# A change to a kernel

A Trainium2 kernel in Tile for eight cores. Each change is traced through the code before it is run; then its result is given, and at the end why.

## The inputs

From the reference program:

~~~python
kernel_name = 'mk_early_fusion_d1_tok_img1024_r4_a8685e'
~~~

The reference program's inputs, by name, type and shape, before any split over the cores:

~~~text
x: bfloat16 [8, 256, 64, 2]
txt: bfloat16 [8, 512, 256]
L0_tok_log_dt: bfloat16 [256]
L0_tok_inv_A_real: bfloat16 [256, 64]
L0_tok_A_imag: bfloat16 [256, 64]
L0_tok_B_ri: bfloat16 [256, 64, 2]
L0_attn_Wq: bfloat16 [256, 1024]
L0_attn_Wk: bfloat16 [256, 256]
L0_attn_Wv: bfloat16 [256, 256]
L0_attn_Wo: bfloat16 [1024, 256]
L0_ffn_Wr: bfloat16 [256, 8]
L0_ffn_br: bfloat16 [8]
L0_ffn_W1: bfloat16 [8, 256, 512]
L0_ffn_b1: bfloat16 [8, 512]
L0_ffn_W2: bfloat16 [8, 512, 256]
L0_ffn_b2: bfloat16 [8, 256]
~~~

## The kernel

This version passes the check below. Parts that the changes do not touch are left out, as marked.

~~~python
import contextlib
import numpy as np
import concourse.bass as bass
import concourse.tile as tile
from concourse import mybir
from concourse.libnrt import PhysicalAddress, logical_to_physical_core_id
from concourse.replica_groups import get_dma_mask_from_physical
F32 = mybir.dt.float32
I32 = mybir.dt.int32
F16 = mybir.dt.float16
BF16 = mybir.dt.bfloat16
ACT = mybir.ActivationFunctionType
ALU = mybir.AluOpType
GROUPS = [list(range(8))]
EPS = 1e-5
NTXT = 512
NTOK = 256
L = 768
def input_shard_spec():
    c = ("core_a", "core_b", "hbm")
    return {
        "x": (None, c, None, None),
        "txt": (c, None, None),
        "L0_tok_log_dt": (c,),
        "L0_tok_inv_A_real": (c, None),
        "L0_tok_A_imag": (c, None),
        "L0_tok_B_ri": (c, None, None),
    }
def rope_table():
    inv = 1.0 / 10000.0 ** (np.arange(0, 64, 2, dtype=np.float64) / 64)
    f = np.arange(L, dtype=np.float64)[None, :] * inv[:, None]
    cos, sin = np.cos(f), np.sin(f)
    c64 = np.concatenate([cos, cos], 0)
    s64 = np.concatenate([-sin, sin], 0)
    return np.stack([np.tile(t, (2, 1)) for t in (c64, s64, -s64)], 1).astype(np.float16)
NS = 15
def routing_tables():
    tri = np.triu(np.ones((128, 128)), 1).astype(np.float16)
    rows = np.zeros((128, 104), np.float32)
    rows[:, 0:4] = 128.0 * np.arange(4)
    rows[:, 4:68] = np.tril(np.ones((8, 8)), -1).reshape(-1)
    rows[:, 68:84] = np.arange(16)
    rows[0:8, 84:92] = np.eye(8)
    rows[:, 92:96] = np.arange(512).reshape(4, 128).T
    rows[:, 96:104] = 16 + np.arange(1024).reshape(4, 2, 128).transpose(2, 1, 0).reshape(128, 8)
    tri = np.concatenate([tri, np.tile(np.arange(128, dtype=np.float16), (128, 1))], 1)
    return tri, rows
def kernel(tc, ins, outs):
    nc = tc.nc
    out = outs[0]
    PS = bass.MemoryType.PSUM
    pe, dve, act, pool = nc.tensor, nc.vector, nc.scalar, nc.gpsimd
    cs_d = nc.inline_tensor(rope_table(), name="rope_cs")
    tri, rows = routing_tables()
    tri_d = nc.inline_tensor(tri, name="tri")
    rows_d = nc.inline_tensor(rows, name="rows")
    code_d = nc.inline_tensor(np.tile(7 - np.arange(16, dtype=np.int32) % 8, (128, 1)), name="code")
    tokens_in = nc.dram_tensor("tokens_in", [NTXT, 256], F16)
    pairs_out = nc.dram_tensor("pairs_out", [16 + 2 * NTXT, 256], F16)
    idb_d = nc.inline_tensor(np.eye(128, dtype=np.float32), name="ident_f32")
    with (
        tc.tile_pool(name="w", bufs=1) as wp,
        tc.tile_pool(name="wk", bufs=2) as wk,
        tc.tile_pool(name="pp", bufs=1) as pp,
        tc.tile_pool(name="sh", bufs=1) as sh_pool,
        tc.tile_pool(name="sh2", bufs=1) as sh2_pool,
        tc.tile_pool(name="ps_s", bufs=2, space=PS) as ps_s,
        tc.tile_pool(name="ps_o", bufs=2, space=PS) as ps_o,
        tc.tile_pool(name="ps_m", bufs=2, space=PS) as ps_m,
    ):
        act.preload_act_table_set("natural_log_exp_and_others")
        txt_sb = wp.tile([128, 4, 256], BF16, name="txt_sb")
        nc.sync.dma_start(txt_sb[:], ins["txt"][0].rearrange("(t p) d -> p t d", p=128))
        idf = wp.tile([128, 128], F32, name="idf")
        nc.scalar.dma_start(idf[:], idb_d[:])
        wqk = wp.tile([128, 2, 1280], BF16, name="wqk")
# ... lines 77 to 79 left out
        def load_wq(a):
            for s in range(2):
                for k in range(2):
                    nc.sync.dma_start(wq_dst[:, k, a, :, s, :], wq_src[:, k, a, s])
        load_wq(0)
        a32 = wp.tile([32, 2, 64], BF16, name="a32")
        b32 = wp.tile([32, 64, 2], BF16, name="b32")
        ldt = wp.tile([32, 1], BF16, name="ldt")
# ... lines 88 to 90 left out
        cs = wp.tile([128, 3, L], F16, name="cs")
        nc.sync.dma_start(cs[:], cs_d[:, :, :])
        nc.sync.dma_start(b32[:], ins["L0_tok_B_ri"][:, :, :])
        xs = wp.tile([128, 2, 64, 2], BF16, name="xs")
# ... lines 95 to 98 left out
        wv = wp.tile([128, 2, 256], BF16, name="wv")
        nc.sync.dma_start(wv[:], ins["L0_attn_Wv"][:, :].rearrange("(k p) n -> p k n", p=128))
        load_wq(1)
        wo = wp.tile([128, 8, 256], BF16, name="wo")
        wr = wp.tile([128, 2, 8], BF16, name="wr")
        br = wp.tile([128, 8], BF16, name="br")
        b1r = wp.tile([32, 128], BF16, name="b1r")
        b2s = wp.tile([128, 256], BF16, name="b2s")
        b1s = wp.tile([128, 512], BF16, name="b1s")
        wcat = wp.tile([128, 8, 2048], BF16, name="wcat")
        w1 = wcat[:, :, 0:1024].rearrange("p e (k n) -> p e k n", k=2)
        w2 = wcat[:, :, 1024:2048].rearrange("p e (k n) -> p e k n", k=4)
        tri_sb = wp.tile([128, 256], F16, name="tri_sb")
        ones = wp.tile([128, 128], F16, name="ones16")
        rows_sb = wp.tile([128, 104], F32, name="rows_sb")
        code = wp.tile([128, 16], I32, name="code_sb")
        for m in (b1s, b2s):
            pool.memset(m[:], 0.0)
        pool.memset(ones[:], 1.0)
        def late_loads():
            nc.sync.dma_start(wo[:], ins["L0_attn_Wo"][:, :].rearrange("(k p) n -> p k n", p=128))
            nc.sync.dma_start(wr[:], ins["L0_ffn_Wr"][:, :].rearrange("(k p) n -> p k n", p=128))
            nc.sync.dma_start(br[:], ins["L0_ffn_br"][:].partition_broadcast(128))
            nc.sync.dma_start(b1r[:], ins["L0_ffn_b1"][:, :].rearrange("e (f p) -> (e f) p", p=128))
            nc.sync.dma_start(b2s[0:8, :], ins["L0_ffn_b2"][:, :])
            nc.sync.dma_start(code[:], code_d[:, :])
        def load_experts():
            for name, k, c, n in [("L0_ffn_W1", i, 512 * i, 512) for i in range(2)] + [("L0_ffn_W2", i, 1024 + 256 * i, 256) for i in range(4)]:
                nc.sync.dma_start(wcat[:, :, c:c + n], ins[name][:, k * 128:(k + 1) * 128, :].rearrange("e p n -> p e n"))
# ... lines 128 to 132 left out
        idh = wp.tile([128, 128], F16, name="idh")
        dve.tensor_copy(idh[:], idf[:])
        idb = wp.tile([128, 128], BF16, name="idb")
        dve.tensor_copy(idb[:], idf[:])
        idf_ones = wp.tile([128, 1], F32, name="ones")
        dve.memset(idf_ones[:], 1.0)
        wsw = wp.tile([128, 2, 256], BF16, name="wsw")
        for kt in range(2):
            src = wqk[:, kt, 1024:1280].rearrange("p (h s d) -> p h s d", s=2, d=32)
            dst = wsw[:, kt, :].rearrange("p (h s d) -> p h s d", s=2, d=32)
            for s in range(2):
                dve.tensor_copy(dst[:, :, s, :], src[:, :, 1 - s, :])
        eps = wp.tile([128, 1], F32, name="eps")
        dve.memset(eps[:], EPS)
        xnT = wp.tile([128, 2, L], F16, name="xnT")
        qx = [wp.tile([128, 8, 2, 256], F16, name="qx%d" % i) for i in range(2)]
        kT = wp.tile([128, 2, 2, L], F16, name="kT")
        vt = wp.tile([128, 6, 4, 65], F16, name="vt")
        dve.memset(vt[:, :, :, 64:65], 1.0)
        xtok = wp.tile([128, 2, 256], F32, name="xtok")
        last = {}
        def copy(eng, dst, src):
            if eng is act:
                return act.activation(dst, src, ACT.Copy)
            return eng.tensor_copy(dst, src)
        def resid(t):
            return xtok[:, t, :] if t < 2 else txt_sb[:, t - 2, :]
        def layer_norm(srcs, dst, tag):
            n = len(srcs)
            mv = wk.tile([128, n, 2], F32, name="mv" + tag, tag="mv" + tag)
            for i, s in enumerate(srcs):
                st = wk.tile([128, 6], F32, name="st" + tag, tag="st")
                dve.bn_stats(st[:], s)
                dve.bn_aggr(mv[:, i, :], st[:])
            r = wk.tile([128, n], F32, name="rs" + tag, tag="rs" + tag)
            act.activation(r[:], mv[:, :, 1], ACT.Ln, bias=eps[:])
            act.activation(r[:], r[:], ACT.Exp, scale=-0.5)
            nb = wk.tile([128, n], F32, name="nb" + tag, tag="nb" + tag)
            dve.scalar_tensor_tensor(nb[:], mv[:, :, 0], -1.0, r[:], op0=ALU.mult, op1=ALU.mult)
            for i, s in enumerate(srcs):
                if i % 2 == 0:
                    last["act"] = act.activation(dst[:, i, :], s, ACT.Identity, scale=r[:, i:i + 1], bias=nb[:, i:i + 1])
                else:
                    last["dve"] = dve.tensor_scalar(dst[:, i, :], s, r[:, i:i + 1], nb[:, i:i + 1], op0=ALU.mult, op1=ALU.add)
        def transpose_x(xn, n, dstT, c0, eng):
            pt = ps_m.tile([128, 2, n, 128], F16, name="pt", tag="m")
            for i in range(n):
                for k in range(2):
                    pe.transpose(pt[:, k, i, :], xn[:, i, k * 128:(k + 1) * 128], idh[:])
            return copy(eng, dstT[:, :, c0:c0 + 128 * n], pt[:].rearrange("p k a b -> p k (a b)"))
        def project_k(kps, c0, n):
            m = len(kps)
            sh = [128, m, n]
            t = wk.tile([128, 2, m, n], F16, name="t_rope", tag="t_rope", bufs=2)
            for v in range(2):
                ps = ps_m.tile([128, m, n], F32, name="ps_k", tag="m")
                for i, kp in enumerate(kps):
                    w = wsw[:, :, kp * 128:(kp + 1) * 128] if v else wqk[:, :, 1024 + kp * 128:1024 + (kp + 1) * 128]
                    for k in range(2):
                        last["pe"] = pe.matmul(ps[:, i, :], w[:, k, :], xnT[:, k, c0:c0 + n], start=k == 0, stop=k == 1)
                dve.tensor_tensor(t[:, v], ps[:], cs[:, v:v + 1, c0:c0 + n].to_broadcast(sh), op=ALU.mult)
            for d0, s0, rows, s in ((0, 0, 64, 0), (64, 32, 32, 0), (96, 0, 32, 0), (0, 64, 64, 1), (64, 96, 32, 1), (96, 64, 32, 1)):
                src = t[s0:s0 + rows]
                dve.tensor_tensor(kT[d0:d0 + rows, kps[0]:kps[0] + m, s, c0:c0 + n], src[:, 0], src[:, 1], op=ALU.add)
        def after(engines, f):
            def step():
                with contextlib.ExitStack() as stack:
                    for e in engines:
                        stack.enter_context(tc.issue_after(last[e].ins))
                    f()
            return step
        def project_q(j, blk, eng):
            c0 = (256, 512, 0)[blk]
            ps = ps_m.tile([128, 2, 256], F32, name="ps_q", tag="m")
            for i in range(2):
                for k in range(2):
                    pe.matmul(ps[:, i, :], wqk[:, k, (j + i) * 128:(j + i + 1) * 128], xnT[:, k, c0:c0 + 256],
                              start=k == 0, stop=k == 1)
            qs = wk.tile([128, 2, 256], F16, name="qs", tag="qs")
            copy(act, qs[:], ps[:])
            for s in range(2):
                rows = slice(64 * s, 64 * s + 64)
                for v in range(2):
                    e = eng if s == v else dve
                    ins_ = e.tensor_tensor(
                        qx[blk % 2][64 * v:64 * v + 64, j:j + 2, s, :], qs[rows],
                        cs[rows, 2 * v:2 * v + 1, c0:c0 + 256].to_broadcast([64, 2, 256]), op=ALU.mult)
                    if e is dve:
                        last["dve"] = ins_
        def project_v(t, eng):
            ps = ps_m.tile([128, 256], F32, name="ps_v", tag="m")
            for k in range(2):
                pe.matmul(ps[:], xnT[:, k, t * 128:(t + 1) * 128], wv[:, k, :], start=k == 0, stop=k == 1)
            copy(eng, vt[:, t, :, 0:64], ps[:].rearrange("p (v d) -> p v d", v=4))
        halves = []
        def scores(j, kt, blk):
            if len(halves) == 0:
                two = pp.tile([128, 2, 2, 2, 256], BF16, name="p", tag="p", bufs=5)
                halves.extend([two[:, 1], two[:, 0]])
            p = halves.pop()
            ps = ps_s.tile([128, 2, 2, 256], F32, name="ps_s", tag="s")
            kp = j // 4
            for i in range(2):
                for s in range(2):
                    last["pe"] = pe.matmul(ps[:, s, i, :], kT[:, kp, s, (kt + i) * 128:(kt + i + 1) * 128],
                                           qx[blk % 2][:, j, s, :], start=True, stop=True)
            last["act"] = act.activation(p, ps[:], ACT.Exp, scale=0.125)
            return p
        rinv = wp.tile([128, 6, 16], F32, name="rinv")
        on_img = wp.tile([128, 2, 16, 64], F16, name="on_img")
        on_txt = wp.tile([128, 4, 16, 64], F16, name="on_txt")
        def on(t):
            return on_img[:, t:] if t < 2 else on_txt[:, t - 2:]
        part = sh2_pool.tile([128, 2, 8, 2, 2, 65], F32, name="part", offset=0)
        def weigh(j, pt):
            kp = j // 4
            po = ps_o.tile([128, 2, 2, 65], F32, name="po", tag="o")
# ... lines 250 to 259 left out
        def normalise(j, po, t0, eng):
            kp, g = divmod(j, 4)
            hv = rinv[:, t0:t0 + 2, 8 * kp:8 * kp + 8].rearrange("p t (s g) -> p s t g", g=4)[:, :, :, g]
            dve.reciprocal(hv, po[:, :, :, 64])
            ov = on(t0)[:, 0:2, 8 * kp:8 * kp + 8, :].rearrange("p t (s g) d -> p s t g d", g=4)[:, :, :, g, :]
            eng.tensor_tensor(ov, po[:, :, :, 0:64], hv.unsqueeze(3).to_broadcast([128, 2, 2, 64]), op=ALU.mult)
        h2 = wp.tile([128, 6, 256], F32, name="h2")
        def out_proj(t, eng=act, where=None):
            oT = out_proj_turn(t, eng, where)
            out_proj_sum(t, oT, where)
        def out_proj_turn(t, eng, where):
            p, tag = where or (ps_m, "m")
            pt = p.tile([128, 8, 128], F16, name="pt_o", tag=tag)
            flat = on(t)[:, 0].rearrange("p h d -> p (h d)")
            for i in range(8):
                pe.transpose(pt[:, i, :], flat[:, i * 128:(i + 1) * 128], idh[:])
            oT = wk.tile([128, 8, 128], F16, name="oT", tag="oT")
            copy(eng, oT[:], pt[:])
            return oT
        def out_proj_sum(t, oT, where):
            p, tag = where or (ps_m, "m")
            ph = p.tile([128, 256], F32, name="ps_h", tag=tag)
            for i in range(8):
                pe.matmul(ph[:], oT[:, i, :], wo[:, i, :], start=i == 0, stop=i == 7)
            dve.tensor_tensor(h2[:, t, :], ph[:], resid(t), op=ALU.add)
        for h in range(2):
            xn_txt = wk.tile([128, 2, 256], F16, name="xn_txt", tag="xn")
            layer_norm([txt_sb[:, 2 * h + i, :] for i in range(2)], xn_txt, "a")
            transpose_x(xn_txt, 2, xnT, NTOK + 256 * h, dve)
        project_k([0], NTOK, NTXT)
        project_q(0, 0, dve)
        for t in range(2, 6):
            project_v(t, act)
        z = wk.tile([128, 2, 16], F32, name="z", bufs=1)
        s2 = wk.tile([128, 4, 16], F32, name="s2", bufs=1)
        Bs = wk.tile([128, 2, 1, 16], F32, name="Bs", bufs=1)
        C = wk.tile([128, 2, 8, 16], F16, name="C", bufs=1)
        E = wk.tile([128, 2, 4, 16], F32, name="E", bufs=1)
        BE = wk.tile([128, 2, 4, 16], F16, name="BE", bufs=1)
        W = sh_pool.tile([128, 2, 33, 16], F32, name="W", offset=0)
        T = sh_pool.tile([128, 2, 16, 16], F32, name="cT", offset=4224)
        U = sh_pool.tile([128, 2, 16, 16], F32, name="cU", offset=6272)
        snd = sh_pool.tile([128, 8, 2, 32], F32, name="snd", offset=4224)
        rcv = sh_pool.tile([128, 8, 2, 32], F32, name="rcv", offset=6272)
        Tp = sh_pool.tile([128, 2, 8, 16], F32, name="cTp", offset=20608)
        Up = sh_pool.tile([128, 2, 8, 16], F32, name="cUp", offset=21632)
        W16 = sh_pool.tile([128, 2, 16, 64], F16, name="W16", offset=8320)
        V16 = sh_pool.tile([128, 2, 33, 16], F16, name="V16", offset=22656)
        T16 = sh_pool.tile([128, 2, 32, 16], F16, name="T16", offset=12416)
        U16 = sh_pool.tile([128, 2, 32, 16], F16, name="U16", offset=14464)
        G16 = sh_pool.tile([128, 2, 4, 8, 16], F16, name="G16", offset=16512)
        def cmul(eng, dr, di, a, b, shape):
            m = shape[2]
            ar = a.to_broadcast(shape)
            t, u = (T16, U16) if a.dtype == F16 else (T, U) if eng is dve else (Tp, Up)
            t, u = t[:, :, 0:m, :], u[:, :, 0:m, :]
            eng.tensor_tensor(t, ar, b[:, 0:1].to_broadcast(shape), op=ALU.mult)
            eng.tensor_tensor(u, ar, b[:, 1:2].to_broadcast(shape), op=ALU.mult)
            eng.tensor_tensor(dr, t[:, 0], u[:, 1], op=ALU.subtract)
            eng.tensor_tensor(di, t[:, 1], u[:, 0], op=ALU.add)
        def tok_inputs():
            pr = ps_o.tile([128, 5, 16], F32, name="pr", tag="o")
# ... lines 322 to 329 left out
            pc = ps_o.tile([128, 2, 2, 64], F32, name="pc", tag="o")
            idv = idb[:].rearrange("p (c h j) -> p c h j", c=4, h=2)
            for hh in range(2):
                for r in range(2):
                    for t in range(2):
                        pe.matmul(pc[hh * 64:hh * 64 + 64, r, t, :], xs[:, t, :, r], idv[:, :, hh, :], start=True, stop=True)
            prs = wk.tile([128, 5, 16], F32, name="prs", bufs=1)
            act.activation(prs[:, 0:2], pr[:, 0:2, :], ACT.Exp)
            act.activation(prs[:, 2:5], pr[:, 2:5, :], ACT.Copy)
            act.activation(C[:], pc[:].rearrange("p r t (c j) -> p r (t c) j", j=16), ACT.Copy)
            dve.tensor_copy(Bs[:, :, 0, :], prs[:, 3:5, :])
            dve.scalar_tensor_tensor(z[:, 0, :], prs[:, 1, :], -0.5, prs[:, 0, :], op0=ALU.mult, op1=ALU.mult)
            dve.scalar_tensor_tensor(z[:, 1, :], prs[:, 2, :], 0.5, prs[:, 0, :], op0=ALU.mult, op1=ALU.mult)
        def tok_mobius():
            zz = wk.tile([128, 2, 16], F32, name="zz", bufs=1)
            dve.tensor_tensor(zz[:], z[:], z[:], op=ALU.mult)
            dve.tensor_tensor(s2[:, 0, :], zz[:, 0, :], zz[:, 1, :], op=ALU.add)
            dve.tensor_scalar(s2[:, 3, :], s2[:, 0, :], -1.0, 1.0, op0=ALU.mult, op1=ALU.add)
            dve.scalar_tensor_tensor(s2[:, 1, :], z[:, 0, :], -2.0, s2[:, 0, :], op0=ALU.mult, op1=ALU.add)
            dve.tensor_scalar(s2[:, 1, :], s2[:, 1, :], 1.0, None, op0=ALU.add)
            dve.reciprocal(s2[:, 2, :], s2[:, 1, :])
            pool.memset(W[:, 0, 0, :], 1.0)
            pool.memset(W[:, 1, 0, :], 0.0)
            dve.tensor_tensor(W[:, 0, 1, :], s2[:, 3, :], s2[:, 2, :], op=ALU.mult)
            dve.scalar_tensor_tensor(W[:, 1, 1, :], z[:, 1, :], 2.0, s2[:, 2, :], op0=ALU.mult, op1=ALU.mult)
        def tok_powers(m):
            cmul(pool if m < 16 else dve, W[:, 0, m + 1:2 * m + 1, :], W[:, 1, m + 1:2 * m + 1, :],
                 W[:, :, 1:m + 1, :], W[:, :, m:m + 1, :], [128, 2, m, 16])
        def tok_late_powers():
            pool.tensor_copy(E[:, :, 0, :], W[:, :, 0, :])
            cmul(pool, E[:, 0, 1:2, :], E[:, 1, 1:2, :], W[:, :, 32:33, :], W[:, :, 32:33, :], [128, 2, 1, 16])
            cmul(pool, E[:, 0, 2:3, :], E[:, 1, 2:3, :], E[:, :, 1:2, :], E[:, :, 1:2, :], [128, 2, 1, 16])
            cmul(pool, E[:, 0, 3:4, :], E[:, 1, 3:4, :], E[:, :, 1:2, :], E[:, :, 2:3, :], [128, 2, 1, 16])
            cmul(pool, BE[:, 0], BE[:, 1], E[:], Bs[:], [128, 2, 4, 16])
        def tok_halves():
            act.activation(V16[:], W[:], ACT.Copy)
            for r in range(2):
                act.activation(W16[:, r, :, 0:33].rearrange("p j a -> p a j"), W[:, r], ACT.Copy)
        def tok_table():
            d = [W16[:, r, :, 33:64].rearrange("p j a -> p a j") for r in range(2)]
            cmul(dve, d[0], d[1], V16[:, :, 1:32, :], V16[:, :, 32:33, :], [128, 2, 31, 16])
        def tok_coeffs():
# ... lines 372 to 378 left out
            dve.tensor_tensor(u, c[1], be[1], op=ALU.mult)
            dve.tensor_tensor(G16[:, 0], t, u, op=ALU.subtract)
            dve.tensor_tensor(t2, c[0], be[1], op=ALU.mult)
            dve.tensor_tensor(u2, c[1], be[0], op=ALU.mult)
            dve.scalar_tensor_tensor(G16[:, 1], t2, -1.0, u2, op0=ALU.mult, op1=ALU.subtract)
        kps = []
        def tok_kernel(part):
            if not kps:
                kps.extend(p.tile([128, 16, 2, 8], F32, name="kps", tag=t) for p, t in ((ps_o, "o"), (ps_m, "m")))
            for j in range(4 * part, 4 * part + 4):
                for bh in range(2):
                    for r in range(2):
                        for hh in range(2):
                            h = slice(hh * 64, hh * 64 + 64)
                            rhs = G16[h, r, :, :, j].rearrange("p (k b) c -> p k b c", b=2)[:, :, bh, :]
                            pe.matmul(kps[hh][bh * 64:bh * 64 + 64, j], W16[h, r, j, :], rhs, start=r == 0, stop=r == 1)
        def tok_send():
            for hh in range(2):
                act.activation(snd[:, :, :, hh * 16:hh * 16 + 16].rearrange("p c k j -> p j k c"), kps[hh][:], ACT.Copy, scale=2.0)
            with tc.collective(replica_groups=GROUPS, shared_outs=[rcv[:]], sems=1) as cc:
                inc = cc.remote_dma_broadcast_einops(
                    rcv[:].rearrange("p c k h -> p c (k h)"), snd[:].rearrange("p c k h -> p c (k h)"),
                    remote_sem=cc.sems[0], rearrange="R P S F -> S P R F")
                cc.wait_inc(cc.sems[0], inc, acquire=[rcv[:]])
        b1T = wp.tile([128, 8, 4], F32, name="b1T")
        def ffn_setup():
            pb1 = ps_m.tile([128, 32], F32, name="pb1", tag="m")
            pe.matmul(pb1[:], b1r[:], idb[0:32, 0:32], start=True, stop=True)
            dve.tensor_copy(b1T[:].rearrange("p e f -> p (e f)"), pb1[:])
        x2T = wp.tile([128, 2, L], F16, name="x2T")
        gate = wp.tile([128, 6, 8], F32, name="gate")
        acc = h2
        def norm2(t0, nt, sparse=False, turn=True):
            xn = xn2[:, t0 - 2:t0] if sparse else wk.tile([128, 2, 256], F16, name="xn2", tag="xn2", bufs=1)
            layer_norm([h2[:, t0 + i, :] for i in range(nt)], xn, "c%d" % nt)
            if turn:
                transpose_x(xn, nt, x2T, t0 * 128, dve)
            return xn
        chosen = wp.tile([128, 2, 4, 8], F32, name="chosen")
        keep16 = wp.tile([128, 4, 8], F16, name="keep16")
        gate2 = wp.tile([128, 4, 2], F32, name="gate2")
        xn2 = wp.tile([128, 4, 256], F16, name="xn2s")
        def route(t0, nt, sparse=False):
            pl = ps_m.tile([128, 4, 8], F32, name="pl", tag="m")
            lg = wk.tile([128, 4, 8], F32, name="lg", tag="lg")
            m8 = wk.tile([128, 4, 8], F32, name="m8", tag="m8")
            for i in range(nt):
                for k in range(2):
                    pe.matmul(pl[:, i, :], x2T[:, k, (t0 + i) * 128:(t0 + i + 1) * 128], wr[:, k, :], start=k == 0, stop=k == 1)
            dve.tensor_tensor(lg[:, 0:nt], pl[:, 0:nt], br[:].unsqueeze(1).to_broadcast([128, nt, 8]), op=ALU.add)
            li = lg[:, 0:nt].rearrange("p t e -> p (t e)").bitcast(I32)
            dve.scalar_tensor_tensor(li, li, -8, code[:, 0:8 * nt], op0=ALU.bitwise_and, op1=ALU.bitwise_or)
# ... lines 431 to 433 left out
            if sparse:
# ... lines 435 to 439 left out
                g = gate2[:, i:i + nt]
                dve.tensor_tensor(g, top, m8[:, 0:nt, 0:1].to_broadcast([128, nt, 2]), op=ALU.subtract)
                act.activation(g, g, ACT.Exp)
                sm = wk.tile([128, 4], F32, name="sm", tag="sm")
                dve.reduce_sum(sm[:, 0:nt], g, axis=mybir.AxisListType.X)
                dve.reciprocal(sm[:, 0:nt], sm[:, 0:nt])
                dve.tensor_tensor(g, g, sm[:, 0:nt].unsqueeze(2).to_broadcast([128, nt, 2]), op=ALU.mult)
                return
            keep = wk.tile([128, 4, 8], F32, name="keep", tag="keep")
            ex = wk.tile([128, 4, 8], F32, name="ex", tag="ex")
            dve.tensor_tensor(keep[:, 0:nt], lg[:, 0:nt], m8[:, 0:nt, 1:2].to_broadcast(sh), op=ALU.is_ge)
            dve.tensor_tensor(ex[:, 0:nt], lg[:, 0:nt], m8[:, 0:nt, 0:1].to_broadcast(sh), op=ALU.subtract)
            act.activation(ex[:, 0:nt], ex[:, 0:nt], ACT.Exp)
            dve.tensor_tensor(ex[:, 0:nt], ex[:, 0:nt], keep[:, 0:nt], op=ALU.mult)
            sm = wk.tile([128, 4], F32, name="sm", tag="sm")
            dve.reduce_sum(sm[:, 0:nt], ex[:, 0:nt], axis=mybir.AxisListType.X)
            dve.reciprocal(sm[:, 0:nt], sm[:, 0:nt])
            dve.tensor_tensor(gate[:, t0:t0 + nt, :], ex[:, 0:nt], sm[:, 0:nt].unsqueeze(2).to_broadcast(sh), op=ALU.mult)
        def bias2(t0, nt, sparse=False):
            g16 = wk.tile([128, 4, 8], F16, name="g16", tag="g16")
            if sparse:
                for c in range(2):
                    dve.tensor_tensor(chosen[:, c], chosen[:, c], gate2[:, :, c:c + 1].to_broadcast([128, 4, 8]), op=ALU.mult)
                dve.tensor_tensor(g16[:], chosen[:, 0], chosen[:, 1], op=ALU.add)
            else:
                dve.tensor_copy(g16[:, 0:nt], gate[:, t0:t0 + nt, :])
            pg = ps_m.tile([8, 4, 128], F16, name="pg", tag="m")
            for i in range(nt):
                pe.transpose(pg[:, i, :], g16[:, i, :], idh[:])
            gT = wk.tile([8, 4, 128], F16, name="gT", tag="gT", bufs=1)
            dve.tensor_copy(gT[:, 0:nt], pg[:, 0:nt])
            return gT
        def bias2_add(t0, nt, gT):
            for i in range(0, nt, 2):
                pa = ps_m.tile([128, 2, 256], F32, name="pa", tag="m")
                for q in range(2):
                    pe.matmul(pa[:, q, :], gT[:, i + q, :], b2s[0:8, :], start=True, stop=True)
                dve.tensor_tensor(acc[:, t0 + i:t0 + i + 2, :], pa[:], h2[:, t0 + i:t0 + i + 2, :], op=ALU.add)
        res = wp.tile([128, 6, 256], BF16, name="res")
        def relu(eng, dst, src, b):
            if eng is act:
                act.activation(dst, src, ACT.Relu, bias=b)
            else:
                dve.tensor_scalar(dst, src, b, 0.0, op0=ALU.add, op1=ALU.max)
        def expert_in(e, t0, hT, engs, wide):
            if wide:
                pw = ps_s.tile([128, 4, 256], F32, name="pw", tag="s")
            for f2 in range(2):
                ph = pw[:, 2 * f2:2 * f2 + 2, :] if wide else ps_m.tile([128, 2, 256], F32, name="ph", tag="m")[:]
                for f in range(2):
                    for k in range(2):
                        c = (2 * f2 + f) * 128
                        pe.matmul(ph[:, f, :], w1[:, e, k, c:c + 128], x2T[:, k, t0 * 128:t0 * 128 + 256],
                                  start=k == 0, stop=k == 1)
                for f in range(2):
                    relu(engs[2 * f2 + f], hT[:, 2 * f2 + f, :], ph[:, f, :], b1T[:, e, 2 * f2 + f:2 * f2 + f + 1])
        def expert_out(e, t0, hT, tiles=(0, 1)):
            py = ps_o.tile([128, 2, 256], F32, name="py", tag="o")
            for q in tiles:
                for f in range(4):
                    pe.matmul(py[:, q, :], hT[:, f, q * 128:(q + 1) * 128], w2[:, e, f, :], start=f == 0, stop=f == 3)
            for q in tiles:
                t = t0 + q
                dst = acc[:, t, :] if e < 7 else res[:, t, :]
                dve.scalar_tensor_tensor(dst, py[:, q, :], gate[:, t, e:e + 1], acc[:, t, :], op0=ALU.mult, op1=ALU.add)
        def ffn_steps(t0, wide):
            tiles = {}
            def enter(e):
                tiles[e] = wk.tile([128, 4, 256], BF16, name="hT", tag="hT", bufs=3)
                expert_in(e, t0, tiles[e], [act, act, act if wide else dve, dve], wide)
            def step(e):
                if e + 2 < 8:
                    enter(e + 2)
                expert_out(e, t0, tiles[e])
            def put(k, f):
                def step():
                    tiles[k] = f()
                return step
            def turn():
                transpose_x(tiles["xn"], 2, x2T, t0 * 128, dve)
                enter(0)
            def weights():
                route(t0, 2)
                enter(1)
            def first():
                bias2_add(t0, 2, tiles["g"])
                enter(2)
                expert_out(0, t0, tiles[0])
            where = (ps_s, "s") if wide else None
            steps = [put("o%d" % t, lambda t=t: out_proj_turn(t, act, where)) for t in (t0, t0 + 1)]
            steps += [lambda t=t: out_proj_sum(t, tiles["o%d" % t], where) for t in (t0, t0 + 1)]
            steps += [put("xn", lambda: norm2(t0, 2, turn=False)), turn, weights, put("g", lambda: bias2(t0, 2)), first]
            steps += [lambda e=e: step(e) for e in range(1, 6)]
            def last_two(q):
                for e in (6, 7):
                    expert_out(e, t0, tiles[e], (q,))
            steps += [lambda: last_two(0), lambda: send(t0 // 2, [0]), lambda: last_two(1), lambda: send(t0 // 2, [1], 4)]
            return steps
        dest = wp.tile([128, 16], I32, name="dest")
        own = wp.tile([1, 16], I32, name="own")
        oh = wp.tile([128, 16], F16, name="oh")
        gs = wp.tile([128, 16], F32, name="gs")
        bsel = wp.tile([128, 4, 16], F32, name="bsel")
        AX = mybir.AxisListType.X
        def small(shape, name):
            return wk.tile([128] + shape, F32, name=name, bufs=1)
        def dispatch():
            pc = ps_m.tile([128, 2, 4, 8], F32, name="pc", tag="m")
# ... lines 548 to 583 left out
            at_low = wk.tile([128, 8, 128], F16, name="at_low", tag="hT", bufs=3)
            at_hi = wk.tile([128, 8, 16], F16, name="at_hi", tag="hT_s", bufs=4)
            is_hi = wk.tile([128, 8, 16], F32, name="is_hi", tag="hT_s", bufs=4)
# ... lines 587 to 592 left out
            pi = ps_m.tile([128, 16], F32, name="pi", tag="m")
            for q in range(8):
                pe.matmul(pi[:], at_low[:, q, :], at_hi[:, q, :], start=q == 0, stop=q == 7)
            token = wk.tile([128, 16], I32, name="token", bufs=1)
# ... lines 597 to 600 left out
            ge = wk.tile([1, 16, 8], F32, name="ge", tag="hT_s", bufs=4)
            dve.tensor_tensor(ge[:], end[0:1].unsqueeze(1).to_broadcast([1, 16, 8]),
                              rows_sb[0:1, 68:84].unsqueeze(2).to_broadcast([1, 16, 8]), op=ALU.is_le)
            own_f = wk.tile([1, 16], F32, name="own_f", bufs=1)
# ... lines 605 to 616 left out
            ph = ps_m.tile([128, 4, 16], F32, name="pbs", tag="m")
# ... lines 618 to 620 left out
            at_pair = wk.tile([128, 8, 16], F16, name="at_pair", tag="hT_s", bufs=4)
            dve.tensor_tensor(at_pair[:], is_hi[:], rows_sb[:, 96:104].unsqueeze(2).to_broadcast([128, 8, 16]), op=ALU.mult)
            pd = ps_m.tile([128, 16], F32, name="pd", tag="m")
# ... lines 624 to 626 left out
            at_gate = wk.tile([128, 8, 16], F16, name="at_gate", tag="hT_s", bufs=4)
            dve.tensor_tensor(at_gate[:].rearrange("p (c i) h -> p c i h", c=2), is_hi[:].rearrange("p (c i) h -> p c i h", c=2),
                              gate2[:].rearrange("p i c -> p c i").unsqueeze(3).to_broadcast([128, 2, 4, 16]), op=ALU.mult)
            pg = ps_m.tile([128, 16], F32, name="pgs", tag="m")
# ... lines 631 to 633 left out
        def slots_weights(i):
            e = nc.values_load(own[0:1, i:i + 1], engines=[mybir.EngineType.SP], min_val=0, max_val=7,
                               skip_runtime_bounds_check_because="a count of comparisons, clamped to 7 above")
            if i < 3:
                w = wt_bufs[i][:]
            else:
                w = pp.tile([128, 2, 2, 2, 256], BF16, name="p", tag="p", bufs=5)[:].rearrange("p a b c n -> p (a b c n)")
            wt[8 + i] = w
            nc.sync.dma_start(w, wcat[:, bass.ds(e, 1), :].rearrange("p e n -> p (e n)"))
        wt, xt, ht = {e: wcat[:, e, :] for e in range(8)}, {}, {}
        xg = sh_pool.tile([128, NS, 256], F16, name="xg", offset=0)
        yg = sh_pool.tile([128, 4, 2, 256], F16, name="yg", offset=7680)
        wt_bufs = [sh_pool.tile([128, 2048], BF16, name="wt%d" % i, offset=11776 + 4096 * i) for i in range(3)]
        def slots_enter(i):
            pt = ps_m.tile([128, 2, 128], F16, name="pt_s", tag="m")
            for k in range(2):
                last["slot"] = pe.transpose(pt[:, k, :], xg[:, i, k * 128:(k + 1) * 128], idh[:])
            xt[i] = wk.tile([128, 2, 128], F16, name="xgT", tag="xgT", bufs=3)
            dve.tensor_copy(xt[i][:], pt[:])
        def slots_hidden(i):
            p, tag = (ps_s, "s") if i > 2 and i % 2 == 0 else (ps_m, "m")
            ph = p.tile([128, 4, 128], F32, name="ph_s", tag=tag)
            for f in range(4):
                for k in range(2):
                    last["slot"] = pe.matmul(ph[:, f, :], wt[i][:, k * 512 + f * 128:k * 512 + (f + 1) * 128], xt[i][:, k, :], start=k == 0, stop=k == 1)
            ht[i] = wk.tile([128, 4, 128], BF16, name="hT_s", tag="hT_s", bufs=4)
            for f in range(4):
                relu((dve, act)[i % 2], ht[i][:, f, :], ph[:, f, :], b1T[:, i, f:f + 1] if i < 8 else bsel[:, f, i - 8:i - 7])
        def slots_leave(i):
            py = ps_o.tile([128, 256], F32, name="py_s", tag="o")
            for f in range(4):
                left[0] = pe.matmul(py[:], ht[i][:, f, :], wt[i][:, 1024 + f * 256:1024 + (f + 1) * 256], start=f == 0, stop=f == 3)
            y = wk.tile([128, 256], F16, name="yt", tag="yt", bufs=4)
            if i % 2:
                act.activation(y[:], py[:], ACT.Copy, scale=gs[:, i:i + 1])
            else:
                dve.tensor_scalar(y[:], py[:], gs[:, i:i + 1], None, op0=ALU.mult)
            puts.append(pool.indirect_dma_start(pairs_out[:, :], bass.IndirectOffsetOnAxis(ap=dest[:, i:i + 1], axis=0), y[:], None))
            for other in puts[:-1]:
                tc.declare_no_dep(puts[-1].ins, other.ins, reason="no two pairs share a slot")
        puts, left = [], [None]
        def fetch():
            for h in range(2):
                nc.sync.dma_start(yg[:, 2 * h:2 * h + 2], pairs_out[16 + 512 * h:528 + 512 * h, :].rearrange("(i c p) d -> p i c d", c=2, p=128))
        def combine(i):
            both = wk.tile([128, 256], F16, name="both", tag="yt", bufs=4)
            pool.tensor_tensor(both[:], yg[:, i, 0, :], yg[:, i, 1, :], op=ALU.add)
            (dve if i < 2 else pool).tensor_tensor(res[:, 2 + i, :], both[:], h2[:, 2 + i, :], op=ALU.add)
        sent = {}
        def join(b):
            with tc.issue_after(sent[1]) if b == 2 else contextlib.nullcontext():
                for i in range(2):
                    combine(2 * b - 2 + i)
            send(b)
        def slot_steps():
            def st(i):
                if i < NS:
                    slots_enter(i)
                if 0 < i <= NS:
                    after(["slot"], lambda: slots_hidden(i - 1))()
                if i > 2:
                    after(["slot"], lambda: slots_leave(i - 3))()
            return [lambda i=i: st(i) for i in range(NS + 3)]
        land_img = on_txt[:].rearrange("p t h d -> p (t h d)").bitcast(BF16).rearrange("p (c d) -> p c d", c=8)
        lands = sh2_pool.tile([128, 2, 8, 512], BF16, name="lands", offset=0)
        land = [land_img, lands[:, 0], lands[:, 1]]
        def send(b, tiles=(0, 1), sends=0):
            c0, c1 = 256 * tiles[0], 256 * tiles[-1] + 256
            src = res[:, 2 * b:2 * b + 2, :].rearrange("p t d -> p (t d)")[:, c0:c1]
            dst = land[b][:, :, c0:c1]
            sem = 3 + tiles[0] if len(tiles) == 1 else b
            cc = meeting[0]
            for arm in tc.SwitchCoreId([mybir.EngineType.Pool]):
# ... lines 707 to 709 left out
                mask = get_dma_mask_from_physical(arm.pa.phys, phys[0])
                cc.remote_dma(dst[:, rank, :], src, remote_sem=cc.sems[sem], pid=root.pnc, routing_id=root.rid,
                              dma_engine_mask=mask, local_sem=cc.sems[5])
                if rank == 0:
# ... lines 714 to 724 left out
        def image_token_stages():
            t = {}
            def sort():
                t["rcl"] = wk.tile([128, 2, 8, 32], F32, name="rcl", tag="t_rope", bufs=2)
                last["dve"] = dve.tensor_copy(t["rcl"][:].rearrange("p k c h -> p c k h"), rcv[:])
            def turn():
                pt = ps_m.tile([128, 2, 256], F32, name="pt_tok", tag="m")
                for i in range(2):
                    for k in range(2):
                        last["pe"] = pe.transpose(pt[:, i, k * 128:(k + 1) * 128],
                                                  t["rcl"][:, k, 4 * i:4 * i + 4, :].rearrange("p c h -> p (c h)"), idf[:])
                last["dve"] = dve.tensor_copy(xtok[:], pt[:])
            def norm():
                t["xn"] = wk.tile([128, 2, 256], F16, name="xn_tok", tag="xn")
                layer_norm([xtok[:, i, :] for i in range(2)], t["xn"], "b")
            def turn_norm():
                last["dve"] = transpose_x(t["xn"], 2, xnT, 0, dve)
            return [sort, turn, norm, turn_norm, lambda: project_k([0, 1], 0, 256), lambda: [project_v(i, dve) for i in range(2)]]
        def text_block(b, placed, strict=16):
            P = {}
            def finish(j):
                po = weigh(j, {kt: P[j, kt] for kt in (2, 4)})
                last["dve"] = dve.tensor_copy(part[:, b, j], po[:])
            def u(j, kt):
                P[j, kt] = scores(j, kt, b)
                if kt == 4 and j:
                    finish(j - 1)
            for i in range(16):
                step = lambda: u(i // 2, (2, 4)[i % 2])
                (after(("pe", "act", "dve"), step) if strict <= i else step)()
                for f in placed.get(i, []):
                    f()
            finish(7)
        def image_key_block(b, placed):
            P = {}
            def finish(j):
                po = weigh(j, {0: P[j]})
                dve.tensor_tensor(part[:, b, j], po[:], part[:, b, j], op=ALU.add)
                normalise(j, part[:, b, j], 2 + 2 * b, pool)
            def u(j):
                P[j] = scores(j, 0, b)
                if j:
                    finish(j - 1)
# ... lines 768 to 772 left out
        def image_query_block(placed):
            P = {}
            def finish(j):
                normalise(j, weigh(j, {kt: P[j, kt] for kt in (2, 4, 0)}), 0, dve)
            def u(j, kt):
                P[j, kt] = scores(j, kt, 2)
                if kt == 4 and j:
                    finish(j - 1)
# ... lines 781 to 784 left out
            finish(7)
        meeting = [None]
        bads = wp.tile([128, 8], F32, name="bads")
        def row_sum_check():
            flat = rinv[:].rearrange("p t h -> p (t h)")
            ok = wk.tile([128, 96], F32, name="ok", bufs=1)
            bad = wk.tile([128, 1], F32, name="bad", bufs=1)
            dve.tensor_scalar(ok[:], flat, 1e-30, None, op0=ALU.is_gt)
            dve.scalar_tensor_tensor(ok[:], flat, 1e25, ok[:], op0=ALU.is_lt, op1=ALU.mult)
            dve.tensor_reduce(bad[:], ok[:], axis=mybir.AxisListType.X, op=ALU.min)
            dve.tensor_scalar(bad[:], bad[:], -1.0, 1.0, op0=ALU.mult, op1=ALU.add)
            cc = meeting[0]
            return cc.remote_dma_broadcast_einops(bads[:].unsqueeze(2), bad[:], remote_sem=cc.sems[0], repeat="R p f -> S p R f")
        def row_sum_verdict(inc):
            meeting[0].wait_inc(meeting[0].sems[0], inc, acquire=[bads[:]])
            pn = ps_m.tile([1, 8], F32, name="pn", tag="m")
            pe.matmul(pn[:], idf_ones[:], bads[:], start=True, stop=True)
            num = wk.tile([1, 1], F32, name="num", bufs=1)
            dve.reduce_sum(num[:], pn[:], axis=mybir.AxisListType.X)
            flag = wk.tile([1, 1], mybir.dt.int32, name="flag", bufs=1)
            dve.tensor_copy(flag[:], num[:])
            return nc.values_load(flag[:], min_val=0, max_val=1024)
        def exact_attention(t, j, s):
            kp, g = divmod(j, 4)
            ps = [ps_s.tile([128, 512], F32, name="ps_x", tag="s"), ps_o.tile([128, 256], F32, name="ps_y", tag="o")]
            m = wk.tile([128, 3], F32, name="m_x", tag="m_x")
            P = wk.tile([128, L], F16, name="p_x", tag="hT", bufs=3)
            for i, (k0, n) in enumerate(((0, 512), (512, 256))):
                pe.matmul(ps[i][:], qx[t // 2 % 2 ^ 1 if t > 1 else 0][:, j, s, t % 2 * 128:t % 2 * 128 + 128], kT[:, kp, s, k0:k0 + n],
                          start=True, stop=True)
                dve.reduce_max(m[:, i:i + 1], ps[i][:], axis=mybir.AxisListType.X)
            dve.tensor_tensor(m[:, 2:3], m[:, 0:1], m[:, 1:2], op=ALU.max)
            dve.tensor_scalar(m[:, 2:3], m[:, 2:3], -0.125, None, op0=ALU.mult)
            act.activation(P[:, 0:512], ps[0][:], ACT.Exp, scale=0.125, bias=m[:, 2:3])
            act.activation(P[:, 512:768], ps[1][:], ACT.Exp, scale=0.125, bias=m[:, 2:3])
            pt = ps_m.tile([128, 6, 128], F16, name="pt_x", tag="m")
            for k in range(6):
                pe.transpose(pt[:, k, :], P[:, k * 128:(k + 1) * 128], idh[:])
            PT = wk.tile([128, 6, 128], F16, name="pT_x", tag="hT", bufs=3)
            dve.tensor_copy(PT[:], pt[:])
            po = ps_m.tile([128, 65], F32, name="po_x", tag="m")
            for k in range(6):
                pe.matmul(po[:], PT[:, k, :], vt[:, k, 2 * kp + s, :], start=k == 0, stop=k == 5)
            h = 8 * kp + 4 * s + g
            dve.reciprocal(rinv[:, t, h:h + 1], po[:, 64:65])
            dve.tensor_scalar(on(t)[:, 0, h, :], po[:, 0:64], rinv[:, t, h:h + 1], None, op0=ALU.mult)
        def q6():
            project_q(6, 0, dve)
        tok_inputs()
        tok_mobius()
        for m in (1, 2, 4, 8):
            tok_powers(m)
        project_q(2, 0, dve)
        project_k([1], NTOK, NTXT)
        text_block(0, {0: [lambda: project_q(4, 0, dve)], 2: [q6], 3: [after(["dve"], lambda: tok_powers(16)), tok_late_powers],
                       9: [after(["act"], tok_halves)], 10: [after(["dve"], tok_table)], 13: [after(["dve"], tok_coeffs)],
                       12: [lambda: project_q(0, 1, pool)]})
        kernels = [after(["pe"], lambda i=i: tok_kernel(i)) for i in range(4)]
        text_block(1, {0: [kernels[0], lambda: project_q(2, 1, dve)], 1: [kernels[1]], 2: [kernels[2], lambda: project_q(4, 1, dve)],
                       3: [kernels[3], after(["act"], tok_send)], 5: [lambda: project_q(6, 1, pool)],
                       6: [ffn_setup],
                       **{i: [f] for i, f in zip((7, 8, 9, 11, 12, 13), image_token_stages())}}, 7)
        image_key_block(0, {j + 1: [lambda j=j: project_q(j, 2, dve)] for j in range(0, 8, 2)})
        def enter_ffn(t0):
            with tc.high_priority():
                norm2(t0, 2, True)
                i = t0 - 2
                nc.sync.dma_start(tokens_in[i * 128:(i + 2) * 128, :].rearrange("(t p) d -> p t d", p=128), xn2[:, i:i + 2, :])
                route(t0, 2, True)
        def dispatch_now():
            with tc.high_priority():
                dispatch()
        def out_proj_now(t):
            with tc.high_priority():
                out_proj(t, dve)
        image_key_block(1, {1: [lambda: out_proj(2)], 3: [lambda: out_proj(3)], 5: [lambda: enter_ffn(2)]})
        for i in range(8):
            pool.memset(lands[:, i // 4, 2 * (i % 4):2 * (i % 4) + 2], 0.0)
        ss, sc = slot_steps(), ffn_steps(0, True)
        image_query_block({0: [lambda: out_proj_now(4)], 1: [lambda: out_proj_now(5)], 4: [lambda: enter_ffn(4)], 8: [dispatch_now],
                           19: [ss[0]], 21: [ss[1]], 23: [ss[2]]})
        for i in range(2):
            pool.memset(land_img[:, 4 * i:4 * i + 4], 0.0)
        for i in range(3, NS - 8):
            slots_weights(i)
        def behind(f):
            def step():
                with tc.issue_after(left[0].ins) if left[0] else contextlib.nullcontext():
                    f()
            return step
        sc = [f if i in (15, 17) else behind(f) for i, f in enumerate(sc)]
        g2 = []
        order = [sc[0], ss[3], sc[1], ss[4], ss[5], sc[2], ss[6], ss[7], sc[3], ss[8], ss[9], ss[10], lambda: g2.append(bias2(2, 4, True)),
                 ss[11], ss[12], sc[4], ss[13], ss[14], ss[15], sc[5], ss[16], ss[17], fetch, lambda: bias2_add(2, 4, g2[0])]
        order += sc[6:9] + [lambda: join(1), sc[9], lambda: join(2)] + sc[10:]
        with tc.collective(replica_groups=GROUPS, shared_outs=[bads[:]] + land, sems=6, alternate_barrier_sems=True) as cc:
            meeting[0] = cc
# ... lines 882 to 887 left out
        with tc.If(unsafe > 0):
            for t in (0, 1, 4, 5, 2, 3):
                if t == 2:
                    for j in range(0, 8, 2):
                        project_q(j, 0, dve)
                for j in range(8):
                    for s in range(2):
# ... lines 895 to 904 left out
~~~

## The check

Each version is built for the chip and then run in the instruction-level simulator with its race detector on. The run must end, and the outputs must be finite and agree with the reference within bounds. A version can fail by a data race, a semaphore race, a deadlock, NaN or inf, wrong values, a read of memory that it has not written, or a refusal by the build. The simulator fills memory that was never written with NaN and refuses most reads of bytes that still belong to an earlier tile. Tile gives a tile its slot at its first write; tiles of one tag take their slots in the order in which the code first writes them, while other ready work may be reordered; a deadlock over slots is found when the kernel is built. The race detector takes semaphore waits and drains, with what follows from them, as order. Queue order serves between TensorE's matmuls and transposes, except in the row-tile case below; on another engine it does not order a compute instruction's write after an earlier compute instruction's read, whatever the distance. It also counts as data races, when nothing orders them, two engines on one PSUM bank and 32-partition quadrant, reads included; two matmuls from different row tiles of one tiling mode into one bank and quadrant; and two Pool instructions in which different Q7 cores both read or both write the same 16 partitions, the cores being counted from each operand's start partition. A wait on an engine's compute instruction covers its earlier compute instructions. Most reads of SBUF or PSUM bytes last written under another tensor's name are refused, padding included.

## Change 1, to the kernel above

~~~diff
--- before.py
+++ after.py
@@ -180,7 +180,7 @@
                 for k in range(2):
                     pe.transpose(pt[:, k, i, :], xn[:, i, k * 128:(k + 1) * 128], idh[:])
             return copy(eng, dstT[:, :, c0:c0 + 128 * n], pt[:].rearrange("p k a b -> p k (a b)"))
-        def project_k(kps, c0, n):
+        def project_k(kps, c0, n, shared=()):
             m = len(kps)
             sh = [128, m, n]
             t = wk.tile([128, 2, m, n], F16, name="t_rope", tag="t_rope", bufs=2)
@@ -193,7 +193,7 @@
                 dve.tensor_tensor(t[:, v], ps[:], cs[:, v:v + 1, c0:c0 + n].to_broadcast(sh), op=ALU.mult)
             for d0, s0, rows, s in ((0, 0, 64, 0), (64, 32, 32, 0), (96, 0, 32, 0), (0, 64, 64, 1), (64, 96, 32, 1), (96, 64, 32, 1)):
                 src = t[s0:s0 + rows]
-                dve.tensor_tensor(kT[d0:d0 + rows, kps[0]:kps[0] + m, s, c0:c0 + n], src[:, 0], src[:, 1], op=ALU.add)
+                (pool if (d0, s) in shared else dve).tensor_tensor(kT[d0:d0 + rows, kps[0]:kps[0] + m, s, c0:c0 + n], src[:, 0], src[:, 1], op=ALU.add)
         def after(engines, f):
             def step():
                 with contextlib.ExitStack() as stack:
@@ -286,7 +286,7 @@
             xn_txt = wk.tile([128, 2, 256], F16, name="xn_txt", tag="xn")
             layer_norm([txt_sb[:, 2 * h + i, :] for i in range(2)], xn_txt, "a")
             transpose_x(xn_txt, 2, xnT, NTOK + 256 * h, dve)
-        project_k([0], NTOK, NTXT)
+        project_k([0], NTOK, NTXT, ((64, 1), (96, 1)))
         project_q(0, 0, dve)
         for t in range(2, 6):
             project_v(t, act)
@@ -337,21 +337,21 @@
             act.activation(prs[:, 0:2], pr[:, 0:2, :], ACT.Exp)
             act.activation(prs[:, 2:5], pr[:, 2:5, :], ACT.Copy)
             act.activation(C[:], pc[:].rearrange("p r t (c j) -> p r (t c) j", j=16), ACT.Copy)
-            dve.tensor_copy(Bs[:, :, 0, :], prs[:, 3:5, :])
-            dve.scalar_tensor_tensor(z[:, 0, :], prs[:, 1, :], -0.5, prs[:, 0, :], op0=ALU.mult, op1=ALU.mult)
-            dve.scalar_tensor_tensor(z[:, 1, :], prs[:, 2, :], 0.5, prs[:, 0, :], op0=ALU.mult, op1=ALU.mult)
+            pool.tensor_copy(Bs[:, :, 0, :], prs[:, 3:5, :])
+            pool.scalar_tensor_tensor(z[:, 0, :], prs[:, 1, :], -0.5, prs[:, 0, :], op0=ALU.mult, op1=ALU.mult)
+            pool.scalar_tensor_tensor(z[:, 1, :], prs[:, 2, :], 0.5, prs[:, 0, :], op0=ALU.mult, op1=ALU.mult)
         def tok_mobius():
             zz = wk.tile([128, 2, 16], F32, name="zz", bufs=1)
-            dve.tensor_tensor(zz[:], z[:], z[:], op=ALU.mult)
-            dve.tensor_tensor(s2[:, 0, :], zz[:, 0, :], zz[:, 1, :], op=ALU.add)
-            dve.tensor_scalar(s2[:, 3, :], s2[:, 0, :], -1.0, 1.0, op0=ALU.mult, op1=ALU.add)
-            dve.scalar_tensor_tensor(s2[:, 1, :], z[:, 0, :], -2.0, s2[:, 0, :], op0=ALU.mult, op1=ALU.add)
-            dve.tensor_scalar(s2[:, 1, :], s2[:, 1, :], 1.0, None, op0=ALU.add)
+            pool.tensor_tensor(zz[:], z[:], z[:], op=ALU.mult)
+            pool.tensor_tensor(s2[:, 0, :], zz[:, 0, :], zz[:, 1, :], op=ALU.add)
+            pool.tensor_scalar(s2[:, 3, :], s2[:, 0, :], -1.0, 1.0, op0=ALU.mult, op1=ALU.add)
+            pool.scalar_tensor_tensor(s2[:, 1, :], z[:, 0, :], -2.0, s2[:, 0, :], op0=ALU.mult, op1=ALU.add)
+            pool.tensor_scalar(s2[:, 1, :], s2[:, 1, :], 1.0, None, op0=ALU.add)
             dve.reciprocal(s2[:, 2, :], s2[:, 1, :])
             pool.memset(W[:, 0, 0, :], 1.0)
             pool.memset(W[:, 1, 0, :], 0.0)
-            dve.tensor_tensor(W[:, 0, 1, :], s2[:, 3, :], s2[:, 2, :], op=ALU.mult)
-            dve.scalar_tensor_tensor(W[:, 1, 1, :], z[:, 1, :], 2.0, s2[:, 2, :], op0=ALU.mult, op1=ALU.mult)
+            pool.tensor_tensor(W[:, 0, 1, :], s2[:, 3, :], s2[:, 2, :], op=ALU.mult)
+            pool.scalar_tensor_tensor(W[:, 1, 1, :], z[:, 1, :], 2.0, s2[:, 2, :], op0=ALU.mult, op1=ALU.mult)
         def tok_powers(m):
             cmul(pool if m < 16 else dve, W[:, 0, m + 1:2 * m + 1, :], W[:, 1, m + 1:2 * m + 1, :],
                  W[:, :, 1:m + 1, :], W[:, :, m:m + 1, :], [128, 2, m, 16])
@@ -834,9 +834,7 @@
         tok_mobius()
         for m in (1, 2, 4, 8):
             tok_powers(m)
-        project_q(2, 0, dve)
-        project_k([1], NTOK, NTXT)
-        text_block(0, {0: [lambda: project_q(4, 0, dve)], 2: [q6], 3: [after(["dve"], lambda: tok_powers(16)), tok_late_powers],
+        text_block(0, {0: [lambda: project_q(2, 0, dve), lambda: project_k([1], NTOK, NTXT)], 1: [lambda: project_q(4, 0, dve)], 2: [q6], 3: [after(["dve"], lambda: tok_powers(16)), tok_late_powers],
                        9: [after(["act"], tok_halves)], 10: [after(["dve"], tok_table)], 13: [after(["dve"], tok_coeffs)],
                        12: [lambda: project_q(0, 1, pool)]})
         kernels = [after(["pe"], lambda i=i: tok_kernel(i)) for i in range(4)]
~~~

### Trace

1. The hunks, in order.
   - `project_k` gains `shared=()`, and the six `kT` adds choose `pool` or `dve` by `(d0, s) in shared`. They read the `t_rope` tile (SBUF, two slots) and write `kT`.
   - The first call, `project_k([0], NTOK, NTXT, ...)`, passes `((64, 1), (96, 1))`.
   - `tok_inputs`: the writes of `Bs` and of `z[:, 0]`, `z[:, 1]` move to Pool; they read `prs`.
   - `tok_mobius`: `zz`, three planes of `s2` and `W[:, 0:2, 1]` move to Pool. `dve.reciprocal` stays.
   - `project_q(2, 0, dve)` and `project_k([1], ...)` move into `text_block(0)` at index 0, and `project_q(4, 0, dve)` moves from index 0 to 1. Tags: "m", "qs", "t_rope".

2. The tuples with `shared`. The list unpacks as `d0, s0, rows, s`.
   - (64,96,32,1) has key (64,1), so Pool reads `t[96:128]` and writes `kT[64:96, 0:1, 1, 256:768]`.
   - (96,64,32,1) has key (96,1), so Pool reads `t[64:96]` and writes `kT[96:128, ...]`.
   - (64,32,32,0) and (96,0,32,0) have s=0 and stay on DVE, as does (0,64,64,1).
   - All parts of `kT[:, 0, s]` are still written once. Each shape in the two Pool adds is [32,1,512] for output and for both inputs. The other calls use the empty default, so every key goes to `dve`.

3. Memory legality. `t` is `wk` SBUF in F16, `kT` is `wp` SBUF in F16, so no PSUM operand reaches Pool there; the PSUM read `ps[:]` stays in the DVE multiply. `prs` is `wk` SBUF, filled by `act.activation(prs[:, 0:2], pr[...])` and `act.activation(prs[:, 2:5], ...)`, so the moved reads do not touch `pr`. `z`, `zz`, `s2`, `Bs` and `W` are SBUF F32. The PSUM rule that GpSimd cannot reach it, stated by the Trainium skill's PSUM page, is therefore kept.

4. Are the opcodes accepted on Pool? `tensor_tensor` and `tensor_copy` appear on Pool in printed code (`cmul(pool, ...)`, `pool.tensor_copy(E...)`). `tensor_scalar` and `scalar_tensor_tensor` on Pool are new here. They are plain fp32 mult, add and subtract work with immediates, no accumulator. The Trainium skill does not say whether the builder takes these forms on Pool; no printed line shows a refusal. This remains a residual doubt.

5. Do the two shifted Pool adds collide between cores? Count cores from each operand's start, 16 partitions each.
   - First add: cores 0 and 1 read 96-111 and 112-127, write 64-79 and 80-95.
   - Second add: cores 0 and 1 read 64-79 and 80-95, write 96-111 and 112-127.
   - Reads of one against reads of the other: disjoint. Writes against writes: disjoint. No read of one touches bytes written by the other, since one tensor is `t` and the other `kT`.

6. Do they collide with full-width Pool neighbours? `pool.memset(ones[:], 1.0)` before has core 4 writing partitions 64-79 of `ones16`, and the first add has core 0 writing 64-79 of `kT`. After, `pool.tensor_copy(Bs...)` has core 6 reading 96-111 of `prs`, where core 0 read 96-111 of `t`. The bytes belong to different tensors: no Pool instruction elsewhere reads this `t` tile or writes `kT`. Taken by bytes, there is no shared access. Taken by partitions alone, ordering would be needed from the waits that Tile emits, which are not printed. A comparable printed pair is `project_q(0, 1, pool)`, whose s=v=1 multiply starts at partition 64 after full-width `tok_late_powers` ops; no printed consumer of `BE` stands between them. It belongs to the version that passes, which lowers the doubt without removing it.

7. Cross-engine order for `t` and `kT`. The Pool adds read `t[:, 0]` and `t[:, 1]` written by the DVE multiplies, a true dependency for which Tile emits a wait. The next writer of that slot is a later `t_rope` tile: two slots, so `project_k([0])` takes one, `project_k([1])` the other, and `rcl` at text block 1 index 7 reuses the first, released only after all accessors, Pool included. `scores` reads `kT[:, kp, s, ...]` on PE and gets waits on both engines.

8. The Möbius chain, by hand. Pool: `Bs`, `z0`, `z1`, `zz = z*z`, `s2[0]`, `s2[3] = 1 - s2[0]`, `s2[1] = s2[0] - 2*z0`, `s2[1] += 1`. DVE: `s2[2] = 1/s2[1]`. Pool: `W` row 0 memsets, then `W[:, 0, 1]` and `W[:, 1, 1]` from `s2[2]`. Every operand is full width, so of what Pool wrote each Q7 core reads only what itself wrote. The Pool-to-DVE-to-Pool hop is tracked data: one forward dependency each way, no cycle. The formulae are unchanged, with fp32 tiles throughout; `tok_powers(1)` then reads `W[:, :, 1:2, :]`. `Bs` is read only at printed `cmul(pool, BE...)`. Left-out lines of `tok_coeffs` cannot be checked for it.

9. Are the moved projections early enough? In `text_block(0)` step i calls `u(i // 2, ...)`, then `placed[i]`.
   - i=0: `u(0,2)` needs `qx` j=0 from `project_q(0, 0, dve)` and `kT` kp=0, both earlier. Then `project_q(2)` and `project_k([1])`.
   - i=1: `u(0,4)`, then `project_q(4)`. i=2: `u(1,2)`, where j=1 came with `project_q(0)`; then `q6`.
   - i=4: j=2, written at index 0. i=8: j=4, kp=1, with `qx` from index 1 and `kT` from index 0. i=12: j=6, from index 2. i=15: j=7, the same.
   All writes precede reads in program order, so Tile sees true dependencies and no unwritten bytes.

10. Slots and `issue_after`. `project_k([1])` still comes second in "t_rope". In block 0 the "m" tiles are short lived: written by PE, consumed by DVE or `act`, no holder waiting on a later one. "o" order stays `pr`, `pc`, then `po` tiles. `qs` has two slots, each freed by the four multiplies.
    At index 3 `after(["dve"], ...)` takes the latest `last["dve"]`, the `part` copy of `finish(0)`. That copy needs scores and `vt`, not `W` powers; so `tok_powers(16)` behind it makes no cycle. `strict=16` adds no edge to block 0's own steps.

11. Buffers in `sh_pool`. `W`, `Tp` and `Up` keep their offsets, and no added tile changes the space used. `snd` overlaps `T` and is written much later.

12. Weighing. Data flow, slots and operand memory hold. The riskiest access is the shifted Pool add into `kT[64:96]` and `kT[96:128]`; disjoint ranges in `(64, 96, 32, 1), (96, 64, 32, 1)` close it between themselves, and Tile's dependencies close it against DVE and PE. What remains is the partition-only reading of the Q7 rule in step 6, and Pool's acceptance of the new forms. The forecast is a pass, with a data race the likeliest alternative.

Verdict before the run: it passes the check (chance of passing: 64 in 100).

### Result

The version was refused by the build.

~~~text
ValueError: I-347: Engine Pool is invalid for TensorScalarPtr instruction. Must be DVE. A scalar_tensor_tensor runs only on the Vector engine (DVE), and the compiler refuses the program. Use nc.vector.scalar_tensor_tensor
~~~

## Trying a fix

The message refuses `scalar_tensor_tensor` on Pool: the instruction it makes, TensorScalarPtr, must be on DVE in that form. Change 1 moved four such calls. Two are in `tok_inputs`, for `z[:, 0, :]` and `z[:, 1, :]`; two are in `tok_mobius`, for `s2[:, 1, :]` and `W[:, 1, 1, :]`. `tok_inputs()` is called first, so the write of `z[:, 0, :]` is the first of them to be traced. Step 4 of the trace held only a doubt about the form. A repair has to mend all four calls, here by giving them the Vector engine, since mending one leaves the next to be refused. The message names no other operation, so the moved `tensor_copy`, `tensor_tensor` and `tensor_scalar` calls, the two shared adds and the moved projections stay.

~~~diff
--- before.py
+++ after.py
@@ -339,6 +339,6 @@
             act.activation(C[:], pc[:].rearrange("p r t (c j) -> p r (t c) j", j=16), ACT.Copy)
             pool.tensor_copy(Bs[:, :, 0, :], prs[:, 3:5, :])
-            pool.scalar_tensor_tensor(z[:, 0, :], prs[:, 1, :], -0.5, prs[:, 0, :], op0=ALU.mult, op1=ALU.mult)
-            pool.scalar_tensor_tensor(z[:, 1, :], prs[:, 2, :], 0.5, prs[:, 0, :], op0=ALU.mult, op1=ALU.mult)
+            dve.scalar_tensor_tensor(z[:, 0, :], prs[:, 1, :], -0.5, prs[:, 0, :], op0=ALU.mult, op1=ALU.mult)
+            dve.scalar_tensor_tensor(z[:, 1, :], prs[:, 2, :], 0.5, prs[:, 0, :], op0=ALU.mult, op1=ALU.mult)
         def tok_mobius():
             zz = wk.tile([128, 2, 16], F32, name="zz", bufs=1)
@@ -346,5 +346,5 @@
             pool.tensor_tensor(s2[:, 0, :], zz[:, 0, :], zz[:, 1, :], op=ALU.add)
             pool.tensor_scalar(s2[:, 3, :], s2[:, 0, :], -1.0, 1.0, op0=ALU.mult, op1=ALU.add)
-            pool.scalar_tensor_tensor(s2[:, 1, :], z[:, 0, :], -2.0, s2[:, 0, :], op0=ALU.mult, op1=ALU.add)
+            dve.scalar_tensor_tensor(s2[:, 1, :], z[:, 0, :], -2.0, s2[:, 0, :], op0=ALU.mult, op1=ALU.add)
             pool.tensor_scalar(s2[:, 1, :], s2[:, 1, :], 1.0, None, op0=ALU.add)
             dve.reciprocal(s2[:, 2, :], s2[:, 1, :])
@@ -352,5 +352,5 @@
             pool.memset(W[:, 1, 0, :], 0.0)
             pool.tensor_tensor(W[:, 0, 1, :], s2[:, 3, :], s2[:, 2, :], op=ALU.mult)
-            pool.scalar_tensor_tensor(W[:, 1, 1, :], z[:, 1, :], 2.0, s2[:, 2, :], op0=ALU.mult, op1=ALU.mult)
+            dve.scalar_tensor_tensor(W[:, 1, 1, :], z[:, 1, :], 2.0, s2[:, 2, :], op0=ALU.mult, op1=ALU.mult)
         def tok_powers(m):
             cmul(pool if m < 16 else dve, W[:, 0, m + 1:2 * m + 1, :], W[:, 1, m + 1:2 * m + 1, :],
~~~

No printed `scalar_tensor_tensor` is left on Pool, so this refusal should go. The values are the same, no tile is added, and the extra crossings between Pool and DVE are tracked dependencies without a cycle. Two risks stay hidden behind the refusal: Pool may also refuse `tensor_scalar`, and the shared adds give cores 0 and 1 partitions that cores 4 to 7 serve in full-width Pool instructions, which may be reported as a race. A pass is somewhat likelier than not. Chance of passing: 62 in 100.

The patched version passed the check.

The run confirms that the refusal concerned these four calls; the patched version, which was not run on a chip, builds and passes. Pool's `tensor_scalar` and the shared `kT` adds stand, so neither risk in the forecast came true in the check. The patch cures the fault. It gives up four of the moved operations and adds crossings between Pool and DVE. Splitting each of the four into a Pool `tensor_scalar` for the immediate and a Pool `tensor_tensor` would be another way to mend it, which was not run.

## Why change 1 failed

The rule that decides the case comes from the message: `scalar_tensor_tensor` is an operation of the Vector engine alone, whatever its operands, memory and shapes. Before the change the four lines were written with `dve`, and that alone protected them. The rule is about this form of the instruction: `tensor_scalar` with immediates builds on Pool in the mult and add forms moved here, as the run of the patched version shows.

On a chip. The build refuses this version, so no program exists and nothing reaches a chip.

The trace in hindsight. Step 4 went wrong. It saw that "`tensor_scalar` and `scalar_tensor_tensor` on Pool are new here", then let arithmetic ("plain fp32 mult, add and subtract") stand in for engine support and left a "residual doubt". The two forms needed separate answers: the patched version keeps `tensor_scalar` on Pool and passes. Step 12 made the pass the forecast and named a data race as the likeliest alternative, although step 4 held the more direct risk.

Printed evidence pointed the other way. Every printed `scalar_tensor_tensor` of the passing kernel is written `dve.`, while the printed compute calls on `pool` are `memset`, `tensor_copy` and `tensor_tensor`. That pattern does not prove the refusal, and `tensor_scalar` was missing from it too, but it deserved more weight than the partition concern in step 6. Step 6 found no shared bytes for the shifted adds; the patched version keeps them and passed.

Step 8 checked order and values of a chain in which four instructions could not be built. Its claim that the formulae are unchanged holds.

To carry over. When an instruction is moved to another engine, check that engine for that exact builder call before tracing data flow. `scalar_tensor_tensor` cannot move from Vector to Pool, though `tensor_scalar` with immediates and `tensor_tensor` can in the mult and add forms moved here, with their operands in SBUF.
